# A change to a kernel

A Trainium2 kernel in raw Bass. Each change is traced through the code before it is run; then its result is given, and at the end why.

## The inputs

From the reference program:

~~~python
kernel_name = 'mk_conv_preact_d2_conv_nhwc128_1a83eb'
~~~

The reference program's inputs, by name, type and shape:

~~~text
x: float32 [4, 32, 128, 128]
L0_conv_norm1_w: float32 [1]
L0_conv_norm1_b: float32 [1]
L0_conv_Kcw: float32 [1, 32, 32, 17, 2]
L0_conv_Ksw: float32 [32, 1]
L0_conv_Qcw: float32 [1, 32, 32, 17, 2]
L0_conv_Qsw: float32 [32, 1]
L0_conv_Vcw: float32 [1, 32, 32, 17, 2]
L0_conv_Vsw: float32 [32, 1]
L0_conv_Pcw: float32 [32, 1, 64, 33, 2]
L0_conv_Psw: float32 [1, 32]
L0_conv_attn_w: float32 [1]
L0_conv_attn_b: float32 [1]
L0_conv_norm2_w: float32 [1]
L0_conv_norm2_b: float32 [1]
L0_conv_m0cw: float32 [1, 1, 64, 33, 2]
L0_conv_m0sw: float32 [1, 1]
L0_conv_m1cw: float32 [1, 1, 64, 33, 2]
L0_conv_m1sw: float32 [1, 1]
L0_conv_mon_w: float32 [1]
L0_conv_mon_b: float32 [1]
L1_conv_weight_real: float32 [32, 32, 128, 65]
L1_conv_weight_imag: float32 [32, 32, 128, 65]
~~~

## The kernel

This version passes the check below. Parts that the changes do not touch are left out, as marked.

~~~python
import math
import numpy as np
import concourse.bass as bass
from concourse import mybir
from contextlib import ExitStack
F32 = mybir.dt.float32
ALU = mybir.AluOpType
ACT = mybir.ActivationFunctionType
AX = mybir.AxisListType
NB, NT, NHD = 4, 32, 32
HH = WW = 128
NI = NB * NT
NG = 32
KW, KH = 33, 64
M2 = KW * KH
# ... lines 16 to 20 left out
NUN = 3 * RW + 1
NCH = NUN // 4
# ... lines 23 to 26 left out
KWF = WW // 2 + 1
CB = 2
NBLK = (KW + 1) // CB
MB = CB * KH
PB = 4
NCK = NHD // PB
# ... lines 33 to 37 left out
def constants():
# ... lines 39 to 48 left out
    tp = 2 * np.pi * np.outer(n, kp) / 128
# ... lines 50 to 107 left out
    even, odd = np.cos(th1), -np.sin(th1)
# ... lines 109 to 123 left out
def bc(ap, dim, n):
    v = ap.unsqueeze(dim)
    shape = list(v.shape)
    shape[dim] = n
    return v.broadcast_to(shape)
class Chain:
    def __init__(self, eng, sem):
        self.eng, self.sem, self.n = eng, sem, 0
    def link(self, ins):
        self.n += 1
        ins.then_inc(self.sem, 1)
        self.eng.wait_ge(self.sem, self.n)
# ... lines 136 to 161 left out
def build(nc, a, c, out):
# ... lines 163 to 169 left out
    POOL_K = (2, 4, 7)
    DVE_K = tuple(k for k in range(NCK) if k not in POOL_K)
    ND, NPL = len(DVE_K), len(POOL_K)
# ... lines 173 to 182 left out
    def sem(name):
        assert name not in names
        names.add(name)
        h = nc.alloc_semaphore(name=name)
        if name not in POOL_TRANSFERS:
            held.append(h)
        return h
    with top:
        def keep(name, shape):
            return top.enter_context(nc.sbuf_tensor(name, shape, F32))
# ... lines 193 to 197 left out
        ident = keep("ident", [128, 128])
# ... lines 199 to 208 left out
        mt = keep("mt", [128, NI])
        pa = keep("pa", [128, KW, 2, KH])
        def v1(name):
            i = vnames.setdefault(name, len(vnames))
            return vec[:, i:i + 1]
# ... lines 214 to 217 left out
        room = keep("room", [128, 4 * M2])
# ... lines 219 to 223 left out
        att = ExitStack()
        gt = att.enter_context(nc.sbuf_tensor("gt", [128, NCH, NHD], F32))
        qkb = att.enter_context(nc.sbuf_tensor("qkb", [128, NHD], F32))
        wvn = att.enter_context(nc.sbuf_tensor("wvn", [2 * NHD, 3, KW, KH], F32))
        with ExitStack() as p1:
            def sb(name, shape):
                return p1.enter_context(nc.sbuf_tensor(name, shape, F32))
            def pb(name, shape):
                return p1.enter_context(nc.psum_tensor(name, shape, F32))
# ... lines 233 to 262 left out
            pw = pb("pw", [128, 512])
# ... lines 264 to 293 left out
            def _(sp):
# ... lines 295 to 305 left out
                def spectra_back(b):
                    for q in s_xs:
                        sp.wait_ge(q, 16 * (GPB // 2) * (b + 1))
                    sp.dma_start(room[32 * b:32 * b + 32, 0:2 * M2], xs[32 * b:32 * b + 32].rearrange("i m k -> i (m k)")).then_inc(s_xt, 16)
# ... lines 310 to 327 left out
            def _(act):
# ... lines 329 to 347 left out
                root.serve(act, nc.scalar, v1("alpha"))
                dc = [0]
                def copy_w(b, u):
# ... lines 351 to 353 left out
                    act.activation(xst[:, u % 2], f2[u % 2][:, :].rearrange("m (i k) -> m i k", i=GI),
                                   ACT.Copy).then_inc(s_e2, 1)
# ... lines 356 to 359 left out
                def copy(b):
                    for u in range(GPB):
# ... lines 362 to 364 left out
                        act.activation(yb[:, u % 2], f1[u % 2][:, :].rearrange("w (i r k) -> w r i k", i=GI, r=2),
                                       ACT.Copy, scale=rt[:, 0, b:b + 1]).then_inc(s_dc, 1)
# ... lines 367 to 380 left out
            def _(pe):
# ... lines 382 to 391 left out
                for i in range(2):
                    for r in range(2):
                        o = 64 * (2 * i + r)
                        m = nc.tensor.matmul(pw[64:64 + KW, o:o + 64], mst[:, i, :, r], ident[64:128, 64:128], start=True, stop=True)
# ... lines 396 to 398 left out
                for i in range(3):
                    m = nc.tensor.transpose(pw[0:2 * RH, 32 * i:32 * i + 32],
                                            col[:, i].rearrange("n r h -> n (r h)"), ident[0:NHD, 0:NHD])
                m.then_inc(s_ct, 1)
                pe.wait_ge(s_cts, 1)
                nc.tensor.matmul(pw[0:NHD, 128:192], colt[:, 0, :], symr[:, :], start=True, stop=True)
                nc.tensor.matmul(pw[0:NHD, 192:256], colt[:, 1, :], symr[:, :], start=True, stop=True)
                nc.tensor.matmul(pw[0:NHD, 256:384], colt[:, 2, :], symv[:, :], start=True, stop=True).then_inc(s_sy, 1)
# ... lines 407 to 431 left out
                for ch in range(NCH):
                    m = nc.tensor.transpose(f1[0][:, 32 * ch:32 * ch + 32],
                                            gg[:, 4 * ch:4 * ch + 4].rearrange("n c h -> n (c h)"), ident[0:NHD, 0:NHD])
                m.then_inc(s_gt, 1)
            @block.vector
            def _(dve):
                ch = Chain(dve, s_c1)
# ... lines 439 to 458 left out
                ch.link(V.tensor_copy(rw[:, 0, :].rearrange("p (g q) -> p g q", q=4), bc(gs[:, 2, :], 2, 4)))
                V.tensor_copy(rw[:, 1, :].rearrange("p (g q) -> p g q", q=4), bc(gs[:, 3, :], 2, 4)).then_inc(s_rw, 1)
# ... lines 461 to 468 left out
                V.tensor_copy(mtr, pw[64:64 + KW, 0:256].rearrange("w (m r h) -> w m r h", m=2, r=2)).then_inc(s_mtr, 1)
                dve.wait_ge(s_ct, 1)
                V.tensor_copy(colt[:, :, :], pw[0:2 * RH, 0:96].rearrange("m (i n) -> m i n", i=3)).then_inc(s_cts, 1)
# ... lines 472 to 480 left out
                ch.link(V.reduce_sum(v1("alpha"), tmpg[:, 0, :], axis=AX.X))
                ch.link(V.tensor_scalar(v1("alpha"), v1("alpha"), 1.0 / NG, None, ALU.mult))
                root.rsqrt(dve, ch, V, v1("alpha"), v1("alpha"))
                dve.wait_ge(s_const, 16 * (len(kept) + len(SCALARS)))
                ch.link(V.tensor_tensor(v1("alpha"), v1("alpha"), scalar["norm1_w"], ALU.mult))
                ch.link(V.tensor_tensor(v1("beta"), v1("alpha"), v1("mean"), ALU.mult))
# ... lines 487 to 497 left out
                for i in range(2):
                    s = V.tensor_copy(kq[:, i, :, 0, :], pw[0:NHD, 128 + 64 * i:192 + 64 * i].rearrange("n (r h) -> n r h", r=2))
                ch.link(V.tensor_copy(vf[:, :, 0, :], pw[0:NHD, 256:384].rearrange("n (r h) -> n r h", r=2)))
# ... lines 501 to 521 left out
                ch.link(V.tensor_tensor(wt[:, 1], wt[:, 1], pr[:, 0], ALU.add))
                ch.link(V.tensor_scalar(vf[:, :, :, :], vf[:, :, :, :], psk, None, ALU.mult))
                V.tensor_tensor(wvn[0:NHD, 0], wt[:, 0], vf[:, 0], ALU.add)
                ch.link(V.tensor_tensor(wt[:, 1], wt[:, 1], vf[:, 1], ALU.add))
                V.tensor_tensor(wvn[0:NHD, 1], wt[:, 1], wvn[0:NHD, 0], ALU.subtract)
                V.tensor_tensor(wvn[0:NHD, 2], wvn[0:NHD, 0], wt[:, 1], ALU.add).then_inc(s_wt, 1)
                ch.link(V.tensor_tensor(qkb[:, :], rows[:, 0, :], rows[:, 1, :], ALU.mult))
                dve.wait_ge(s_gt, 1)
                s = V.tensor_tensor(gt[:, :, :], f1[0][:, 0:32 * NCH].rearrange("p (k n) -> p k n", k=NCH), bc(cm[:, :], 2, NHD), ALU.mult)
                ch.link(s)
        pt = att.enter_context(nc.sbuf_tensor("pt", [128, NCK, NI], F32))
        vsel = att.enter_context(nc.sbuf_tensor("vsel", [128, NCK, NT], F32))
        selk = att.enter_context(nc.sbuf_tensor("selk", [2 * NHD, NCK, 128], F32))
# ... lines 535 to 540 stand in the diff
            return MB if blk < NBLK - 1 else KH
        def load_block(sp, blk):
            u, m = blk % 2, width(blk)
            for b in range(NB):
                sp.dma_start(xb[:, u, 3 * b * m:3 * (b + 1) * m],
# ... lines 546 to 551 stand in the diff
            def pb(name, shape):
                return p2.enter_context(nc.psum_tensor(name, shape, F32))
# ... lines 554 to 561 stand in the diff
            z = room[:, 2 * M2:2 * M2 + 4096].rearrange("p (u b n s) -> p u b n s", u=2, b=NB, n=16)
            gram = sb("gram", [128, NT])
# ... lines 564 to 575 stand in the diff
            s_wvs = sem("value_weights_stored")
            s_wg = sem("gram_weights_loaded")
            s_xn = sem("region_columns_normed")
            s_xh = sem("other_columns_normed")
            s_fac = sem("region_factors_ready")
            s_fac2 = sem("negative_factors_ready")
            s_sum = sem("parts_summed")
            s_xns = sem("normed_spectrum_stored")
            s_c2 = sem("p2_vector_steps")
            s_t = sem("gram_chunk_transposed")
            s_tc = sem("gram_chunk_copied")
            s_tw = sem("gram_chunk_weighted")
# ... lines 588 to 590 left out
            s_rc = sem("region_chunk_copied")
            s_z, s_zg = sem("score_products_ready"), sem("gpsimd_score_products_ready")
# ... lines 593 to 596 left out
            s_pt = sem("probabilities_transposed")
            s_vp = sem("value_scalars_loaded")
            block = p2.enter_context(nc.Block())
            NZ = 2 * NCH
            NDV = 11
            def columns_of(k, v):
                return tp[k % 2 if v == 0 else 2][:, 0:NI]
            BESIDE = [2 if j < KW - NZ + 2 else 1 if j < NZ - 2 else 0 for j in range(NZ)]
# ... lines 605 to 608 left out
            def _(sp):
                sp.dma_start(wg[:, :], c["wg"]).then_inc(s_wg, 16)
                sp.dma_start(ny[:, :], c["ny"]).then_inc(s_wg, 16)
                sp.dma_start(dsel[:, :], c["dsel"]).then_inc(s_vp, 16)
                for i, n in enumerate(("Vsw", "Psw")):
                    sp.dma_start(vpc[:, i, :], bass.AP(a["L0_conv_" + n].tensor, 0, [[0, 128], [1, NHD]])).then_inc(s_vp, 16)
                for v in range(2):
                    sp.dma_start(selk[NHD * v:NHD * v + NHD, :, :], c["selk"].rearrange("n (k i) -> n k i", k=NCK)).then_inc(s_sel, 16)
                sp.wait_ge(s_xn, 1)
                sp.wait_ge(s_xh, 1)
                main = xns[0:(NBLK - 1) * NI * 3 * MB].rearrange("(q i r v h) -> i r v q h", q=NBLK - 1, r=3, v=CB, h=KH)
                tail = xns[(NBLK - 1) * NI * 3 * MB:].rearrange("(i r h) -> i r h", r=3, h=KH)
                for r in range(2):
                    for v in range(CB):
                        sp.dma_start(main[:, r + 1, v], xt[:, v:KW - 1:CB, r, :]).then_inc(s_xns, 16)
                    sp.dma_start(tail[:, r + 1], xt[:, KW - 1, r, :]).then_inc(s_xns, 16)
                sp.wait_ge(s_sum, 1)
                for v in range(CB):
                    sp.dma_start(main[:, 0, v], xsum[:, v:KW - 1:CB, :]).then_inc(s_xns, 16)
                sp.dma_start(tail[:, 0], xsum[:, KW - 1, :]).then_inc(s_xns, 16)
                full, rest = (NBLK - 1) * MB, KH
                sp.dma_start(wvn[NHD:2 * NHD].rearrange("n r w h -> n (r w h)"), wvn[0:NHD].rearrange("n r w h -> n (r w h)")).then_inc(s_wvs, 16)
                for n, k in enumerate(POOL_K):
                    heads = wvn[PB * k:PB * k + PB].rearrange("n r w h -> n r (w h)")
                    for r in range(3):
                        sp.dma_start(wv[:, 0:3 * NPL * full].rearrange("j (q n r m) -> j q n r m", q=NBLK - 1, n=NPL, r=3)[:, :, n, r],
                                     heads[:, r, 0:full].rearrange("j (q m) -> j q m", m=MB)).then_inc(s_wvs, 16)
                    sp.dma_start(wv[:, 3 * NPL * full:].rearrange("j (n r m) -> j n r m", n=NPL, r=3)[:, n], heads[:, :, full:]).then_inc(s_wvs, 16)
                sp.wait_ge(s_xns, 16 * 9)
                sp.wait_ge(s_wvs, 16 * (1 + 4 * NPL))
                sp.wait_ge(s_r, 2 * NCH)
                for blk in range(2):
                    load_block(sp, blk)
            @block.gpsimd
            def _(pool):
                pool.wait_ge(s_xn, 1)
                pool.wait_ge(s_xh, 1)
                nc.gpsimd.tensor_tensor(xsum[:, :, :], xt[:, :, 0, :], xt[:, :, 1, :], ALU.add).then_inc(s_sum, 1)
                for j in range(NZ):
                    k, half = j // 2, j % 2
                    pool.wait_ge(s_rc, 2 * k + 1)
                    wait(pool, s_zu, j - 1)
# ... lines 651 to 656 stand in the diff
                act.activation(xt[:, RW:KW], xt[:, RW:KW], ACT.Copy, scale=v1("alpha")).then_inc(s_xh, 1)
                act.wait_ge(s_fac, 1)
                act.activation(xr[:, 1, 0:RW], xr[:, 0, 0:RW], ACT.Copy)
                act.activation(xr[:, 1, RW:2 * RW], xr[:, 0, 2 * RW:3 * RW], ACT.Copy, scale=-1.0)
                act.activation(xr[:, 1, 2 * RW:3 * RW], xr[:, 0, RW:2 * RW], ACT.Copy, scale=-1.0).then_inc(s_fac2, 1)
                def region(k):
                    for v in range(2):
                        i = 2 * k + v
                        act.wait_ge(s_r, i + 1)
                        act.activation(xrm[:, v, k, :], columns_of(k, v), ACT.Copy).then_inc(s_rc, 1)
                def gram_copies(kw):
                    act.wait_ge(s_t, kw + 1)
                    wait(act, s_gr, kw - 1)
                    act.activation(xg[:, kw % 2, 0, :], tg[kw % 2][:, 0:NI], ACT.Copy).then_inc(s_tc, 1)
                    if kw < KW - 1:
                        act.activation(xg[:, kw % 2, 1, :], tg[kw % 2][:, 0:NI], ACT.Copy, scale=wg[:, kw:kw + 1]).then_inc(s_tw, 1)
                    else:
                        act.wait_ge(s_ny, 1)
                        act.activation(xg[:, kw % 2, 1, :], pny, ACT.Copy).then_inc(s_tw, 1)
                region(0)
                act.wait_ge(s_wg, 32)
                for j in range(NZ):
                    if j % 2 == 0 and j // 2 + 1 < NCH:
                        region(j // 2 + 1)
                    for kw in beside(j):
                        gram_copies(kw)
# ... lines 683 to 690 stand in the diff
                    for v in range(2):
                        wait(pe, s_rc, 2 * k + v - 1)
                        if v == 0:
                            wait(pe, s_z, 2 * k - 2)
                        nc.tensor.transpose(columns_of(k, v), xr[:, v, 4 * k:4 * k + 4].rearrange("p c h -> p (c h)"), ident[:, :]).then_inc(s_r, 1)
                def gram_transpose(kw):
                    wait(pe, s_tc, kw - 1)
                    wait(pe, s_tw, kw - 1)
                    nc.tensor.transpose(tg[kw % 2][:, 0:NI], xt[:, kw].rearrange("p r h -> p (r h)"), ident[:, :]).then_inc(s_t, 1)
                def gram_step(kw):
                    pe.wait_ge(s_tc, kw + 1)
                    if kw == KW - 1:
                        nc.tensor.matmul(pny, ny[:, :], xg[:, kw % 2, 0, :], start=True, stop=True).then_inc(s_ny, 1)
                    pe.wait_ge(s_tw, kw + 1)
                    nc.tensor.matmul(pgr[:, 0:NI], xg[:, kw % 2, 0, :], xg[:, kw % 2, 1, :],
                                     start=(kw == 0), stop=(kw == KW - 1)).then_inc(s_gr, 1)
                def scores(j):
                    k, half = j // 2, j % 2
                    pe.wait_ge(s_rc, 2 * k + 2)
                    pe.wait_ge(s_z, j + 1)
                    pe.wait_ge(s_zg, j + 1)
                    for b in range(NB):
                        m = nc.tensor.matmul(psc[32 * b:32 * b + 32, 512 * half:512 * half + 512],
                                             xrm[:, 1, k, 32 * b:32 * b + 32],
                                             z[:, j % 2, b].rearrange("p n s -> p (n s)"), start=(k == 0), stop=(k == NCH - 1))
                    m.then_inc(s_zu, 1)
                pe.wait_ge(s_fac, 1)
                pe.wait_ge(s_fac2, 1)
                region(0)
                pe.wait_ge(s_xn, 1)
                pe.wait_ge(s_xh, 1)
                for j in range(NZ):
                    if j % 2 == 0 and j // 2 + 1 < NCH:
                        region(j // 2 + 1)
                    for kw in beside(j):
                        gram_transpose(kw)
# ... lines 727 to 732 stand in the diff
                                            prob[:, k].rearrange("p s j -> p (s j)"), ident[:, :])
                    if k in (NCK // 2 - 1, NCK - 1):
                        m.then_inc(s_pt, 1)
            @block.vector
            def _(dve):
                ch = Chain(dve, s_c2)
                V = nc.vector
                dve.wait_ge(s_vp, 48)
                ch.link(V.tensor_tensor(vpc[:, 0, :], vpc[:, 0, :], vpc[:, 1, :], ALU.mult))
                heads = vpc[:, 0, :].rearrange("p (k j) -> p k j", j=PB)
                ch.link(V.tensor_tensor(heads, heads, bc(dsel[:, NT:NT + PB], 1, NCK), ALU.mult))
                ch.link(V.reduce_sum(vp[:, :], heads, axis=AX.X))
                V.tensor_tensor(vsel[:, :, :], bc(dsel[:, 0:NT], 1, NCK), bc(vp[:, :], 2, NT), ALU.mult)
                dve.wait_ge(s_xt, 16 * NB)
                ch.link(V.tensor_scalar(xt[:, 0:RW], xt[:, 0:RW], v1("alpha"), None, ALU.mult))
# ... lines 748 to 755 left out
                for j in range(NZ):
                    k, half = j // 2, j % 2
                    dve.wait_ge(s_rc, 2 * k + 1)
                    wait(dve, s_zu, j - 1)
                    w = gt[:, k, 16 * half:16 * half + NDV]
                    xx = columns_of(k, 0).rearrange("p (b s) -> p b s", b=NB)
                    V.tensor_tensor(z[:, j % 2, :, 0:NDV], bc(bc(w, 1, NB), 3, NT), bc(xx, 2, NDV), ALU.mult).then_inc(s_z, 1)
                dve.wait_ge(s_gr, KW)
                for b in range(NB):
                    s = V.tensor_copy(gram[32 * b:32 * b + 32, :], pgr[32 * b:32 * b + 32, 32 * b:32 * b + 32])
                ch.link(s)
                ch.link(V.tensor_tensor(sco[:, :, :], bc(qkb[:, :], 2, NT), bc(gram[:, :], 1, NHD), ALU.mult))
                dve.wait_ge(s_zu, NZ)
                ch.link(V.tensor_tensor(sco[:, :, :], sco[:, :, :], psc[:, :].rearrange("p (n s) -> p n s", n=NHD), ALU.add))
                ch.link(V.reduce_max(mx[:, :], sco[:, :, :], axis=AX.X))
                V.tensor_tensor(sco[:, :, :], sco[:, :, :], bc(mx[:, :], 2, NT), ALU.subtract).then_inc(s_mx, 1)
                dve.wait_ge(s_ex, 1)
                ch.link(V.reduce_sum(mx[:, :], ex[:, :, :], axis=AX.X))
# ... lines 774 to 781 stand in the diff
        def mix_tile(pe, t, pm, s_mm, s_mc, first):
            wait(pe, s_mc, t - first - 1)
            nc.tensor.matmul(pm[t % 2][:, :], mt[:, :], xa[:, t * 512:t * 512 + 512], start=True, stop=True).then_inc(s_mm, 1)
        def copy_mixed(act, t, pm, ms, sq, s_mm, s_mc, s_ms, s_sq, first):
            u, n = t % 2, t - first
            act.wait_ge(s_mm, n + 1)
            wait(act, s_ms[u], 16 * (n // 2))
            nc.scalar.activation(ms[:, u], pm[u][:, :], ACT.Identity, bias=v1("cbeta")).then_inc(s_mc, 1)
            act.wait_ge(s_mc, n + 1)
            act.dma_start(mixd.rearrange("i h w -> i (h w)")[:, t * 512:t * 512 + 512], ms[:, u]).then_inc(s_ms[u], 16)
            wait(act, s_sq, n)
            nc.scalar.activation(sq[:, :], ms[:, u], ACT.Square, accum_out=ssq[:, t:t + 1]).then_inc(s_sq, 1)
        with ExitStack() as p3:
            def sb(name, shape):
                return p3.enter_context(nc.sbuf_tensor(name, shape, F32))
# ... lines 797 to 828 stand in the diff
                    wait(sp, s_qp, NPL * (blk - 1))
# ... lines 830 to 835 stand in the diff
            def _(pool):
                for blk in range(NBLK):
                    m = width(blk)
# ... lines 839 to 848 stand in the diff
                        copy_mixed(act, t, pm, ms, sq, s_mm, s_mc, s_ms, s_sq, 0)
                    act.wait_ge(s_qpu, NPL * (blk + 1))
                    wait(act, s_ac, blk - 1)
                    act.activation(a0[:, u, 0:m], acc[u][:, 0:m], ACT.Copy).then_inc(s_a0, 1)
                for q in s_ms:
# ... lines 854 to 877 stand in the diff
                            qk, used = q2[:, t % 2], s_qpu
# ... lines 879 to 916 stand in the diff
                    first = a0[:, u, 0:m].rearrange("p (w h) -> p w h", h=KH)
                    up, down = (acc[u][:, r * m:r * m + m].rearrange("p (w h) -> p w h", h=KH) for r in (1, 2))
# ... lines 919 to 932 stand in the diff
                        wait(dve, s_qu, t - 1)
                        V.tensor_tensor(q1[:, t % 2, :, :, 0:m], bc(pw[t % 4][:, 0:3 * m].rearrange("p (r m) -> p r m", r=3), 2, NB), spectra(blk), ALU.mult).then_inc(s_q, 1)
                        if n == 1 and blk:
                            combine(blk - 1)
                combine(NBLK - 1)
        att.close()
        fac = ExitStack()
        c1b, c2b = (fac.enter_context(nc.sbuf_tensor(n, [128, NI], F32)) for n in ("c1b", "c2b"))
        qh = fac.enter_context(nc.sbuf_tensor("qh", [128, 128], F32))
        cols = fac.enter_context(nc.sbuf_tensor("cols", [128, 2, 4, 2, NI], F32))
        pair0 = cols[:, :, :, :, :].rearrange("p u q s i -> p (u q s i)").rearrange("p (v i w) -> p v i w", v=2, i=GI)
        ahead = ExitStack()
        mg5 = ahead.enter_context(nc.sbuf_tensor("mg5", [128, GPB, GI, WW], F32))
        mixr = mixd.rearrange("i h w -> h i w")
        DC = (slice(None), 0, 0, slice(0, 1))
        def mulv(ch, V, out, x_, y_):
            ch.link(V.tensor_tensor(out, x_, y_, ALU.mult))
        def product(ch, V, dst, src, t, lo, hi):
# ... lines 951 to 955 left out
            ch.link(V.tensor_tensor(dst[:, lo:hi], bc(wr, 2, 2), src[:, lo:hi], ALU.mult))
# ... lines 957 to 969 left out
        with ExitStack() as p4:
            def sb(name, shape):
                return p4.enter_context(nc.sbuf_tensor(name, shape, F32))
            def pb(name, shape):
                return p4.enter_context(nc.psum_tensor(name, shape, F32))
            zp = sb("zp4", [128, KW, 2, KH])
            fs = sb("fs4", [128, KW, 2, KH])
            t4 = sb("t4", [128, 2, 2, 9, KH])
            ta = sb("t4a", [128, 2, 9 * 2 * KH])
            cs = sb("cs4", [128, 2, 128])
            m0c = sb("m0c4", [128, 2, KH])
            dcm = sb("dcm4", [128, 128])
            en = sb("en4", [128, 24])
            dg = sb("dg4", [128, 3, NI])
            xt4 = room[:, 0:2 * M2]
            pmx = [pb(f"pmx{i}", [128, 512]) for i in range(3)]
            ps = [pb(f"ptr4_{i}", [128, 512]) for i in range(3)]
            psy = pb("psy4", [128, 512])
            pbc = pb("pbc4", [128, 512])
# ... lines 989 to 995 left out
            s_z, s_zp = sem("p4_products_ready"), sem("p4_spectrum_ready")
# ... lines 997 to 999 left out
            block = p4.enter_context(nc.Block())
# ... lines 1001 to 1010 left out
            def _(pe):
                def mixed(j):
# ... lines 1013 to 1016 left out
                    nc.tensor.matmul(pmx[j % 3][:, 0:128 * (hi - lo)], mt[:, :], xt4[:, 128 * lo:128 * hi], start=True, stop=True).then_inc(s_mx, 1)
                nc.tensor.transpose(psy[:, 0:128], pa[:, 0].rearrange("p r h -> p (r h)"), ident[:, :]).then_inc(s_sa, 1)
# ... lines 1019 to 1025 left out
                pe.wait_ge(s_z, 1)
                nc.tensor.transpose(psy[:, 256:384], zp[:, 0].rearrange("p r h -> p (r h)"), ident[:, :]).then_inc(s_sa, 1)
# ... lines 1028 to 1031 left out
                for q, chunks in enumerate(ROWS):
                    pe.wait_ge(s_zp, q + 1)
                    for j in chunks:
                        lo, hi = kw_of(j)
                        wait(pe, s_trc, n - 2)
                        for kw in range(lo, hi):
                            o = ps[n % 3][:, 128 * (kw - lo):128 * (kw - lo) + 128]
                            m = nc.tensor.matmul(o, zp[:, kw].rearrange("p r h -> p (r h)"), dg[:, 0, :], start=True, stop=(kw > 0))
                            if kw == 0:
                                pe.wait_ge(s_dc, 1)
                                nc.tensor.matmul(o, dcm[:, :], ident[:, :], start=False, stop=True)
# ... lines 1043 to 1049 left out
            def _(act):
# ... lines 1051 to 1068 left out
                def product_energy(g):
                    act.wait_ge(s_z, g + 1)
                    columns_energy("z", zp, g, 17)
                A.activation(v1("warm4"), ident[:, 0:1], ACT.Sqrt)
                act.wait_ge(s_sa, 1)
                A.activation(cs[:, 0], psy[:, 0:128], ACT.Copy).then_inc(s_cs, 1)
# ... lines 1075 to 1091 left out
                A.activation(cs[:, 1], psy[:, 256:384], ACT.Copy).then_inc(s_cs, 1)
# ... lines 1093 to 1102 left out
                for chunks in ROWS:
                    for j in chunks:
                        lo, hi = kw_of(j)
                        act.wait_ge(s_tr, n + 1)
                        A.activation(tt[:, lo:hi], ps[n % 3][:, 0:128 * (hi - lo)].rearrange("p (j i) -> p j i", i=NI), ACT.Copy).then_inc(s_trc, 1)
                        n += 1
                A.activation(v1("warm5"), ident[:, 0:1], ACT.Gelu)
                act.wait_ge(s_trc, NC4)
            @block.vector
            def _(dve):
                ch = Chain(dve, s_v4)
# ... lines 1114 to 1117 left out
                V.tensor_scalar(m0c[:, 0, 0:1], m0c[:, 0, 0:1], v1("cbeta"), None, ALU.add).then_inc(s_col, 1)
                def residual(j):
# ... lines 1120 to 1122 left out
                    V.tensor_tensor(fs[:, first:hi], pmx[j % 3][:, 128 * (first - lo):128 * (hi - lo)].rearrange("p (w r h) -> p w r h", r=2, h=KH), pa[:, first:hi], ALU.add).then_inc(s_fs, 1)
                e1, e2, ez, t, r = v1("e1"), v1("e2"), v1("ez"), v1("t"), v1("r")
                for g, (lo, hi) in enumerate(COLS):
# ... lines 1126 to 1136 left out
                    product(ch, V, zp, fs, t4[:, g % 2], lo, hi).then_inc(s_z, 1)
# ... lines 1138 to 1169 left out
                V.tensor_scalar(dg[:, 0, :], ident[:, :], r, None, ALU.mult).then_inc(s_dg, 1)
# ... lines 1171 to 1178 left out
                V.tensor_scalar(dg[:, 1, :], ident[:, :], v1("skg"), None, ALU.mult).then_inc(s_dg, 1)
                V.tensor_scalar(dg[:, 2, :], ident[:, :], g_, None, ALU.mult).then_inc(s_dg, 1)
# ... lines 1181 to 1192 left out
        def inverse_h(pe, b, u, ts, pz, s_ts, s_s1, s_z):
            g = GPB * b + u
            pe.wait_ge(s_ts, g + 1)
            wait(pe, s_z, g)
# ... lines 1197 to 1200 left out
        def inverse_w(pe, b, u, zs, pi, s_z, s_s2, s_add):
            g = GPB * b + u
            pe.wait_ge(s_z, g + 1)
# ... lines 1204 to 1210 left out
        with ExitStack() as p5:
            def sb(name, shape):
                return p5.enter_context(nc.sbuf_tensor(name, shape, F32))
            def pb(name, shape):
                return p5.enter_context(nc.psum_tensor(name, shape, F32))
# ... lines 1216 to 1221 left out
            odd = sb("odd5", [128, 2, GI, 32])
# ... lines 1223 to 1229 left out
            pw = pb("pw5", [2 * KW, GI * KH])
            pq = pb("pq5", [128, 512])
            s_ts, s_s1, s_z, s_s2 = sem("p5_spectra_staged"), sem("p5_rows_done"), sem("p5_rows_copied_back"), sem("p5_pixels_done")
# ... lines 1233 to 1241 left out
            def _(sp):
# ... lines 1243 to 1253 left out
                sp.dma_start(room[:, 2 * M2:4 * M2], bass.AP(mpl.tensor, 2 * M2, [[0, 128], [1, 2 * M2]])).then_inc(s_m1, 16)
# ... lines 1255 to 1279 left out
            def _(pe):
# ... lines 1281 to 1287 left out
                def forward_w(b, u):
# ... lines 1289 to 1291 left out
                    nc.tensor.matmul(pq[0:2 * KW, 0:32 * GI], fw2[:, :], odd[:, u % 2].rearrange("w i k -> w (i k)"), start=True, stop=True).then_inc(s_f3, 1)
                    nc.tensor.matmul(pw[:, 0:33 * GI], fw1[:, :], even[:, u % 2].rearrange("w i k -> w (i k)"), start=True, stop=True).then_inc(s_f2, 1)
# ... lines 1294 to 1308 left out
            def _(act):
                def rows_back(b, u):
# ... lines 1311 to 1313 left out
                    act.activation(zs[0:KP, u % 2], pz[0:KP, :].rearrange("m (i h) -> m i h", i=GI), ACT.Copy).then_inc(s_z, 1)
                def forward_copy(b, u):
# ... lines 1316 to 1320 left out
                    act.activation(odd[:, u % 2], v[:, :, 33:65], ACT.Copy).then_inc(s_e1, 1)
                def sines_copy(b, u):
# ... lines 1323 to 1325 left out
                    act.activation(sines[:, u % 2], pq[0:2 * KW, 0:32 * GI].rearrange("m (i k) -> m i k", i=GI), ACT.Copy).then_inc(s_sn, 1)
# ... lines 1327 to 1343 left out
            def _(dve):
                V = nc.vector
                V.memset(pz[32:64, :], 0.0).then_inc(s_pz, 1)
                def scale(b, u):
# ... lines 1348 to 1350 left out
                    V.tensor_tensor(pre[:, u % 2], mg[:, u], bc(c1b[:, bass.ds(g * GI, GI)], 2, WW), ALU.mult).then_inc(s_m5, 1)
# ... lines 1352 to 1381 left out
        with ExitStack() as p6:
            def sb(name, shape):
                return p6.enter_context(nc.sbuf_tensor(name, shape, F32))
            def pb(name, shape):
                return p6.enter_context(nc.psum_tensor(name, shape, F32))
# ... lines 1387 to 1397 left out
            s_z, s_en = sem("p6_products_ready"), sem("p6_energy_sums_done")
# ... lines 1399 to 1411 left out
            def _(pe):
                pe.wait_ge(s_z, 1)
                nc.tensor.transpose(psy[:, 0:128], zp[:, 0].rearrange("p r h -> p (r h)"), ident[:, :]).then_inc(s_sa, 1)
# ... lines 1415 to 1429 left out
            def _(act):
# ... lines 1431 to 1434 left out
                def product_energy(g, n):
                    lo, hi = max(COLS[g][0], 1), COLS[g][1]
                    act.wait_ge(s_z, g + 1)
                    squares(n, zp[:, lo:hi].rearrange("p w r h -> p (w r h)"), g, ROOT2)
                A.activation(v1("warm6"), ident[:, 0:1], ACT.Sqrt)
                A.activation(pa[:, :, :, :], pa[:, :, :, :], ACT.Copy, scale=v1("g")).then_inc(s_pg, 1)
                product_energy(0, 1)
                act.wait_ge(s_sa, 1)
                A.activation(cs[:, :], psy[:, 0:128], ACT.Copy).then_inc(s_cs, 1)
# ... lines 1444 to 1451 left out
                for chunks in ROWS:
                    for j in chunks:
                        lo, hi = kw_of(j)
                        act.wait_ge(s_tr, n + 1)
                        A.activation(tt[:, lo:hi], ps[n % 4][:, 0:128 * (hi - lo)].rearrange("p (j i) -> p j i", i=NI), ACT.Copy).then_inc(s_trc, 1)
# ... lines 1457 to 1459 left out
            def _(dve):
# ... lines 1461 to 1465 left out
                for g, (lo, hi) in enumerate(COLS):
# ... lines 1467 to 1469 left out
                    last.then_inc(s_z, 1)
# ... lines 1471 to 1479 left out
                    dve.wait_ge(s_z, g + 1)
# ... lines 1481 to 1509 left out
                V.tensor_scalar(dg[:, :], ident[:, :], c2, None, ALU.mult).then_inc(s_dg, 1)
# ... lines 1511 to 1517 left out
        with ExitStack() as p7:
            def sb(name, shape):
                return p7.enter_context(nc.sbuf_tensor(name, shape, F32))
            def pb(name, shape):
                return p7.enter_context(nc.psum_tensor(name, shape, F32))
# ... lines 1523 to 1530 left out
            s_ts, s_s1, s_z, s_s2 = sem("p7_spectra_staged"), sem("p7_rows_done"), sem("p7_rows_copied_back"), sem("p7_pixels_done")
# ... lines 1532 to 1571 left out
            def _(act):
                def stage(b, u):
                    g = GPB * b + u
                    wait(act, s_s1, g - 1)
                    act.activation(ts[:, u % 2], tt[:, :, bass.ds(g * GI, GI)], ACT.Copy).then_inc(s_ts, 1)
                def rows_back(b, u):
# ... lines 1578 to 1580 left out
                    act.activation(zs[0:KP, u % 2], pz[0:KP, :].rearrange("m (i h) -> m i h", i=GI), ACT.Copy).then_inc(s_z, 1)
                def forward_copy(b, u):
# ... lines 1583 to 1586 left out
                    act.activation(y1[:, bass.ds(g * GI, GI), 66:129], v[:, :, 65:128], ACT.Copy).then_inc(s_e1, 1)
# ... lines 1588 to 1626 left out
        with ExitStack() as p8:
            def sb(name, shape):
                return p8.enter_context(nc.sbuf_tensor(name, shape, F32))
            def pb(name, shape):
                return p8.enter_context(nc.psum_tensor(name, shape, F32))
# ... lines 1632 to 1744 left out
            def _(pe):
# ... lines 1746 to 1749 left out
                def spectrum(c_, u):
                    pe.wait_ge(s_col, c_ + 1)
                    for q in range(SL):
                        for j in range(2):
                            for s in range(2):
                                for p in range(2):
                                    for half in range(2):
                                        b = 2 * half + j
                                        at = KWF if s == 0 else (2 * KWF if p == 0 else 0)
# ... lines 1759 to 1814 left out
            def _(act):
# ... lines 1816 to 1831 left out
                for c_ in range(NCHK):
# ... lines 1833 to 1836 left out
                    act.activation(neg[:, c_ % 2].rearrange("p q b c w -> p q (b c) w"), mixed(c_)[:, :, 1].rearrange("p q b c w -> p q (b c) w"), ACT.Copy).then_inc(s_nc, 1)
                    if c_ + 2 < NCHK:
                        rows(c_ + 2)
                def rows_copy(b, u):
# ... lines 1841 to 1843 left out
                    act.activation(zz[:, u % 2], px[u % 2][:, :].rearrange("k (j e) -> k j e", j=GI), ACT.Copy).then_inc(s_hc, 1)
# ... lines 1845 to 1849 left out
            def _(dve):
# ... lines 1851 to 1861 left out
                V.tensor_scalar(mo[:, :, :], mo[:, :, :], 1.0 / NT, None, ALU.mult).then_inc(s_mo8, 1)
# ... lines 1863 to 1870 left out
                V.tensor_tensor(wbat[:, :, :], bc(wide[:, :], 1, NB), bc(gs[:, 2, :], 2, 4 * KWF), ALU.mult).then_inc(s_wb, 1)
                y0 = y1[:, :, 0].rearrange("w (b i) -> w b i", b=NB)
                V.tensor_tensor(y0, y0, bc(gs[:, 0, :], 2, NT), ALU.subtract).then_inc(s_b0, 1)
# ... lines 1874 to 1945 left out
~~~

## The check

Each version is built for the chip and then run in the instruction-level simulator with its race detector on. The run must end, and the outputs must be finite and agree with the reference within bounds. A version can fail by a data race, a semaphore race, a deadlock, NaN or inf, wrong values, a read of memory that it has not written, or a refusal by the build. The simulator fills memory that was never written with NaN and refuses most reads of bytes that still belong to an earlier tile.

## Change 1, to the kernel above

~~~diff
--- before.py
+++ after.py
@@ -535,6 +535,11 @@
         lead = att.enter_context(nc.sbuf_tensor("lead", [128, M2 + 2 * NUN * RH], F32))
         wb = lead[:, 0:2 * NPL * 3 * MB].rearrange("p (u m) -> p u m", u=2)
         xb = lead[:, 2 * NPL * 3 * MB:2 * (NPL + NB) * 3 * MB].rearrange("p (u m) -> p u m", u=2)
+        q2 = att.enter_context(nc.sbuf_tensor("q2", [128, 2, 3, NB, MB], F32))
+        q0 = room[:, 2 * M2 + 1024:2 * M2 + 1024 + 3 * NB * MB].rearrange("p (r b m) -> p r b m", r=3, b=NB)
+        pw = [att.enter_context(nc.psum_tensor(f"pw{i}", [128, 512], F32)) for i in range(4)]
+        s_w3 = sem("head_weights_spread")
+        s_q, s_qp = sem("vector_products_ready"), sem("gpsimd_products_ready")
         s_sel = sem("head_selection_loaded")
         s_blk = sems("block_loaded", 2)
         def width(blk):
@@ -546,6 +551,18 @@
                              bass.AP(xns.tensor, blk * NI * 3 * MB + b * NT * 3 * m, [[3 * m, NT], [0, PB], [1, 3 * m]])).then_inc(s_blk[u], 16)
             sp.dma_start(wb[:, u, 0:NPL * 3 * m],
                          bass.AP(wv.tensor, blk * NPL * 3 * MB, [[0, NT], [NPL * 3 * M2, PB], [1, NPL * 3 * m]])).then_inc(s_blk[u], 16)
+        def spectra(blk):
+            m = width(blk)
+            return xb[:, blk % 2, 0:NB * 3 * m].rearrange("p (b r m) -> p r b m", r=3, m=m)
+        def weights(blk, n):
+            m = width(blk)
+            return wb[:, blk % 2, 3 * n * m:3 * (n + 1) * m].rearrange("p (r m) -> p r m", r=3)
+        def spread(pe, t):
+            blk, k = t // ND, DVE_K[t % ND]
+            m = width(blk)
+            g = slice(NHD * (t % 2), NHD * (t % 2) + NHD)
+            nc.tensor.matmul(pw[t % 4][:, 0:3 * m].rearrange("p (r m) -> p r m", r=3), selk[g, k, :],
+                             wvn[g, :, CB * blk:CB * blk + m // KH, :].rearrange("n r w h -> n r (w h)"), start=True, stop=True).then_inc(s_w3, 1)
         with ExitStack() as p2:
             def sb(name, shape):
                 return p2.enter_context(nc.sbuf_tensor(name, shape, F32))
@@ -554,8 +571,8 @@
             xt = room[:, 0:2 * M2].rearrange("p (k z h) -> p k z h", k=KW, z=2)
             xsum = lead[:, 0:M2].rearrange("p (k h) -> p k h", k=KW)
             xr = lead[:, M2:M2 + 2 * NUN * RH].rearrange("p (v n h) -> p v n h", v=2, n=NUN)
-            dsel = sb("dsel", [128, NT + PB])
-            vpc = sb("vpc", [128, 2, NHD])
+            odd = room[:, 2 * M2 + 4096:4 * M2]
+            dsel, vpc = odd[:, 0:NT + PB], odd[:, 64:128].rearrange("p (r n) -> p r n", r=2)
             vp = sb("vp", [128, NCK])
             xrm = sb("xrm", [128, 2, NCH, NI])
             xg = sb("xg", [128, 2, 2, NI])
@@ -564,12 +581,12 @@
             wg = sb("wg", [128, KW])
             ny = sb("ny", [128, 128])
             sco = sb("sco", [128, NHD, NT])
-            ex = sb("ex", [128, NHD, NT])
+            ex = sco
             mx = sb("mx", [128, NHD])
-            prob = sb("prob", [128, NCK, NT, PB])
+            prob = room[:, 2 * M2:2 * M2 + 1024].rearrange("p (k s j) -> p k s j", k=NCK, s=NT)
             by_head = prob[:, :, :, :].rearrange("p k s j -> p k j s")
-            tp = [pb(f"tp{i}", [128, 512]) for i in range(3)]
-            tg = [pb(f"tg{i}", [128, 512]) for i in range(2)]
+            tp = pw[0:3]
+            tg = [pw[3], pb("tg1", [128, 512])]
             pgr = pb("pgr", [128, 512])
             psc = pb("psc", [128, 1024])
             pny = tp[2][:, NI:2 * NI]
@@ -651,6 +668,9 @@
                     w = gt[:, k, 16 * half + NDV:16 * half + 16]
                     xx = xrm[:, 0, k, :].rearrange("p (b s) -> p b s", b=NB)
                     nc.gpsimd.tensor_tensor(z[:, j % 2, :, NDV:16], bc(bc(w, 1, NB), 3, NT), bc(xx, 2, 16 - NDV), ALU.mult).then_inc(s_zg, 1)
+                pool.wait_ge(s_blk[0], 16 * (NB + 1))
+                for t in range(2):
+                    nc.gpsimd.tensor_tensor(q2[:, t], bc(weights(0, t), 2, NB), spectra(0), ALU.mult).then_inc(s_qp, 1)
             @block.scalar
             def _(act):
                 act.wait_ge(s_xt, 16 * NB)
@@ -683,8 +703,9 @@
                 act.wait_ge(s_mx, 1)
                 act.activation(ex[:, :, :], sco[:, :, :], ACT.Exp).then_inc(s_ex, 1)
                 act.wait_ge(s_ex, 1)
-                act.wait_ge(s_pt, 1)
-                act.activation(pt[:, 0:NCK // 2, :], psc[:, 0:512].rearrange("p (k i) -> p k i", i=NI), ACT.Copy)
+                for half in range(2):
+                    act.wait_ge(s_pt, half + 1)
+                    act.activation(pt[:, NCK // 2 * half:NCK // 2 * (half + 1), :], psc[:, 512 * half:512 * half + 512].rearrange("p (k i) -> p k i", i=NI), ACT.Copy)
             @block.tensor
             def _(pe):
                 def region(k):
@@ -727,6 +748,14 @@
                     scores(j)
                     for kw in beside(j):
                         gram_step(kw)
+                pe.wait_ge(s_sel, 32)
+                pe.wait_ge(s_wvs, 16 * (1 + 4 * NPL))
+                pe.wait_ge(s_z, NZ)
+                pe.wait_ge(s_rc, 2 * NCH)
+                pe.wait_ge(s_tc, KW)
+                pe.wait_ge(s_tw, KW)
+                for t in range(4):
+                    spread(pe, t)
                 pe.wait_ge(s_p, 1)
                 for k in range(NCK):
                     m = nc.tensor.transpose(psc[:, 128 * k:128 * k + 128],
@@ -774,8 +803,9 @@
                 ch.link(V.reciprocal(mx[:, :], mx[:, :]))
                 exk, mxk = ex[:, :, :].rearrange("p (k j) s -> p k j s", j=PB), mx[:, :].rearrange("p (k j) -> p k j", j=PB)
                 V.tensor_tensor(by_head, exk, bc(mxk, 3, NT), ALU.mult).then_inc(s_p, 1)
-                dve.wait_ge(s_pt, 2)
-                V.tensor_copy(pt[:, NCK // 2:NCK, :], psc[:, 512:1024].rearrange("p (k i) -> p k i", i=NI))
+                dve.wait_ge(s_w3, 1)
+                dve.wait_ge(s_blk[0], 16 * (NB + 1))
+                V.tensor_tensor(q0, bc(pw[0][:, 0:3 * MB].rearrange("p (r m) -> p r m", r=3), 2, NB), spectra(0), ALU.mult).then_inc(s_q, 1)
         NMX = HH * WW // 512
         MIXB = 2
         MIX3 = MIXB * (NBLK - 1)
@@ -797,32 +827,24 @@
             def pb(name, shape):
                 return p3.enter_context(nc.psum_tensor(name, shape, F32))
             q1 = sb("q1", [128, 2, 3, NB, MB])
-            q2 = sb("q2", [128, 2, 3, NB, MB])
             a0 = sb("a0", [128, 2, MB])
             at = sb("at", [128, NI])
             ms = sb("ms", [128, 2, 512])
             sq = sb("sq", [128, 512])
-            pw = [pb(f"pw{i}", [128, 512]) for i in range(4)]
             acc = [pb(f"acc{i}", [128, 512]) for i in range(2)]
             pm = [pb(f"pm{i}", [128, 512]) for i in range(2)]
             s_am, s_at = sem("skip_mixing_summed"), sem("skip_mixing_copied")
-            s_cb, s_mt, s_v3 = sem("mixed_offset_ready"), sem("mixing_matrix_ready"), sem("p3_vector_steps")
-            s_w3 = sem("head_weights_spread")
-            s_q, s_qp = sem("vector_products_ready"), sem("gpsimd_products_ready")
+            s_cb, s_mt = sem("mixed_offset_ready"), sem("mixing_matrix_ready")
+            s_az, s_cv = sem("skip_mixing_cleared"), sem("mixed_offset_copied")
             s_qu, s_qpu = sem("vector_products_used"), sem("gpsimd_products_used")
             s_a0, s_ac = sem("first_sums_copied"), sem("block_combined")
             s_mm = sem("images_mixed")
             s_mc = sem("mixed_images_copied")
             s_ms = sems("mixed_images_stored", 2)
             s_sq = sem("squares_summed")
-            MIX_AT = (3, 6)
+            MIX_AT, MIX_FIRST = (3, 6), (5, 6)
+            FIRST_ORDER = (0, 2, 4, 1, 3, 5, 6, 7)
             block = p3.enter_context(nc.Block())
-            def spectra(blk):
-                m = width(blk)
-                return xb[:, blk % 2, 0:NB * 3 * m].rearrange("p (b r m) -> p r b m", r=3, m=m)
-            def weights(blk, n):
-                m = width(blk)
-                return wb[:, blk % 2, 3 * n * m:3 * (n + 1) * m].rearrange("p (r m) -> p r m", r=3)
             @block.sync
             def _(sp):
                 for blk in range(2, NBLK):
@@ -830,6 +852,7 @@
                     wait(sp, s_q, ND * (blk - 1))
                     load_block(sp, blk)
                     if blk == 2:
+                        sp.wait_ge(s_qu, 1)
                         sp.dma_start(room[:, 0:2 * M2], xs.rearrange("i m k -> i (m k)")).then_inc(s_x4, 16)
                         sp.dma_start(room[:, 2 * M2:4 * M2], bass.AP(mpl.tensor, 0, [[0, 128], [1, 2 * M2]])).then_inc(s_m0, 16)
             @block.gpsimd
@@ -839,10 +862,21 @@
                     pool.wait_ge(s_blk[blk % 2], 16 * (NB + 1) * (blk // 2 + 1))
                     for n in range(NPL):
                         t = NPL * blk + n
+                        if t < 2:
+                            continue
                         wait(pool, s_qpu, t - 1)
                         nc.gpsimd.tensor_tensor(q2[:, t % 2, :, :, 0:m], bc(weights(blk, n), 2, NB), spectra(blk), ALU.mult).then_inc(s_qp, 1)
             @block.scalar
             def _(act):
+                act.wait_ge(s_am, 1)
+                act.wait_ge(s_az, 1)
+                for b in range(NB):
+                    i = slice(32 * b, 32 * b + 32)
+                    m = act.activation(at[i, i], pm[0][i, i], ACT.Copy)
+                m.then_inc(s_at, 1)
+                act.wait_ge(s_cb, 1)
+                act.activation(v1("cbeta"), pm[1][:, 0:1], ACT.Copy).then_inc(s_cv, 1)
+                act.wait_ge(s_cv, 1)
                 for blk in range(NBLK):
                     u, m = blk % 2, width(blk)
                     for t in range(MIXB * blk, min(MIX3, MIXB * blk + MIXB)):
@@ -854,24 +888,18 @@
                     act.wait_ge(q, 16 * MIX3 // 2)
             @block.tensor
             def _(pe):
-                def spread(t):
-                    blk, k = t // ND, DVE_K[t % ND]
-                    m = width(blk)
-                    g = slice(NHD * (t % 2), NHD * (t % 2) + NHD)
-                    nc.tensor.matmul(pw[t % 4][:, 0:3 * m].rearrange("p (r m) -> p r m", r=3), selk[g, k, :],
-                                     wvn[g, :, CB * blk:CB * blk + m // KH, :].rearrange("n r w h -> n r (w h)"), start=True, stop=True).then_inc(s_w3, 1)
-                pe.wait_ge(s_sel, 32)
-                for t in range(4):
-                    spread(t)
-                for b in range(NB):
-                    i = slice(32 * b, 32 * b + 32)
-                    for k in range(NCK):
-                        m = nc.tensor.matmul(pm[0][i, i], vsel[:, k, :], pt[:, k, i], start=(k == 0), stop=(k == NCK - 1))
-                m.then_inc(s_am, 1)
+                def skip_mixing():
+                    for b in range(NB):
+                        i = slice(32 * b, 32 * b + 32)
+                        for k in range(NCK):
+                            m = nc.tensor.matmul(pm[0][i, i], vsel[:, k, :], pt[:, k, i], start=(k == 0), stop=(k == NCK - 1))
+                    m.then_inc(s_am, 1)
                 for blk in range(NBLK):
                     u, m = blk % 2, width(blk)
                     wait(pe, s_ac, blk - 1)
-                    for k in range(NCK):
+                    order = range(NCK) if blk else FIRST_ORDER
+                    mix_at = MIX_AT if blk else MIX_FIRST
+                    for k in order:
                         if k in POOL_K:
                             t = NPL * blk + POOL_K.index(k)
                             pe.wait_ge(s_qp, t + 1)
@@ -879,38 +907,31 @@
                         else:
                             t = ND * blk + DVE_K.index(k)
                             pe.wait_ge(s_q, t + 1)
-                            qk, used = q1[:, t % 2], s_qu
+                            qk, used = q1[:, t % 2] if t else q0, s_qu
                         for b in range(NB):
                             rows = slice(32 * b, 32 * b + 32)
                             e = nc.tensor.matmul(acc[u][rows, 0:3 * m].rearrange("p (r m) -> p r m", r=3), pt[:, k, rows], qk[:, :, b, 0:m],
-                                                 start=(k == 0), stop=(k == NCK - 1))
+                                                 start=(k == order[0]), stop=(k == order[-1]))
                         e.then_inc(used, 1)
-                        if blk == 0 and k == 1:
+                        if blk == 0 and k == 4:
+                            skip_mixing()
+                        if blk == 0 and k == 3:
                             pe.wait_ge(s_at, 1)
                             nc.tensor.matmul(pm[1][:, 0:1], at[:, :], v1("beta"), start=True, stop=True).then_inc(s_cb, 1)
-                        if blk == 0 and k == MIX_AT[0]:
+                        if blk == 0 and k == mix_at[0]:
                             pe.wait_ge(s_mt, 1)
                         if k in DVE_K and t % 2 == 1:
                             for n in (t + 3, t + 4):
                                 if n < ND * NBLK:
-                                    spread(n)
-                        if k in MIX_AT[:MIXB] and MIXB * blk < MIX3:
-                            mix_tile(pe, MIXB * blk + MIX_AT.index(k), pm, s_mm, s_mc, 0)
+                                    spread(pe, n)
+                        if k in mix_at[:MIXB] and MIXB * blk < MIX3:
+                            mix_tile(pe, MIXB * blk + mix_at.index(k), pm, s_mm, s_mc, 0)
             @block.vector
             def _(dve):
                 V = nc.vector
-                ch = Chain(dve, s_v3)
-                def skip_mixing():
-                    dve.wait_ge(s_am, 1)
-                    for b in range(NB):
-                        i = slice(32 * b, 32 * b + 32)
-                        m = V.tensor_copy(at[i, i], pm[0][i, i])
-                    m.then_inc(s_at, 1)
                 def mixing_matrix():
                     dve.wait_ge(s_at, 1)
-                    V.scalar_tensor_tensor(mt[:, :], at[:, :], v1("alpha"), ident[:, :], ALU.mult, ALU.add)
-                    dve.wait_ge(s_cb, 1)
-                    V.tensor_copy(v1("cbeta"), pm[1][:, 0:1]).then_inc(s_mt, 1)
+                    V.scalar_tensor_tensor(mt[:, :], at[:, :], v1("alpha"), ident[:, :], ALU.mult, ALU.add).then_inc(s_mt, 1)
                 def combine(blk):
                     u, m = blk % 2, width(blk)
                     dve.wait_ge(s_a0, blk + 1)
@@ -919,14 +940,14 @@
                     dst = pa[:, CB * blk:CB * blk + m // KH]
                     V.tensor_tensor(dst[:, :, 1], up, first, ALU.add)
                     V.tensor_tensor(dst[:, :, 0], first, down, ALU.subtract).then_inc(s_ac, 1)
-                ch.link(V.memset(at[:, :], 0.0))
+                V.memset(at[:, :], 0.0).then_inc(s_az, 1)
                 for blk in range(NBLK):
                     u, m = blk % 2, width(blk)
                     for n in range(ND):
                         t = ND * blk + n
-                        if t == 1:
-                            skip_mixing()
-                        if t == 2:
+                        if t == 0:
+                            continue
+                        if t == 4:
                             mixing_matrix()
                         dve.wait_ge(s_w3, t + 1)
                         dve.wait_ge(s_blk[u], 16 * (NB + 1) * (blk // 2 + 1))
~~~

### Trace

1. Hunks in order.
- Att level: `q2`, four banks `pw`, and `s_w3`, `s_q`, `s_qp` move before p2. `q0` is a view of `room`.
- `spectra`, `weights` and `spread` move up.
- p2 tensors: `dsel` and `vpc` go into `room`; `ex = sco`; `prob` goes into `room`; `tp = pw[0:3]`, `tg[0] = pw[3]`.
- gpsimd p2: products t=0,1 into `q2`.
- scalar p2: both halves of `pt`.
- tensor p2: six waits, then `spread` 0..3.
- vector p2: the `s_pt` wait and copy are replaced by product 0 into `q0`.
- p3: `s_v3` goes; `s_az` and `s_cv` are new; `MIX_FIRST`, `FIRST_ORDER`. sync gains a wait on `s_qu`. gpsimd skips t<2. scalar copies `at` and `cbeta`. tensor is reordered. vector loses both copies, and `s_mt` moves onto the `mt` write.

2. Sizes. `4 * c` units of 32 rows filling 128 columns give RH=32; NCH is NUN//4. ND=5, NPL=3, NCK=8, NBLK=17, MB=128, M2=2112. `room` has 8448 columns. `xt` is 0..4224, `z` 4224..8320, `odd` 8320..8448 (`dsel` 36 columns, `vpc` 64..128), `prob` 4224..5248 and `q0` 5248..6784. All lie in bounds, and `prob`, `q0` and `odd` are mutually disjoint.

3. Do `prob` and `q0` overwrite live `z`? The vector engine passes `dve.wait_ge(s_zu, NZ)` before either write. Each `s_zu` follows a matmul that waited for `s_z` and `s_zg`, so every `z` read and write is over.

4. PSUM in p2: `pw` 4 + `tg1` 1 + `pgr` 1 + `psc` 2 = 8 banks. In p3: 4 + 2 + 2 = 8. Both fit exactly. SBUF in p2 grows by 12288 B and shrinks by 144+256+4096+4096 B, a net 3696 B; in p3 the net is nil.

5. Does `spread` 0..3 overwrite banks still being read? Readers of `tp[0]`/`tp[1]` are the scalar copies (`s_rc` to 2*NCH) and the vector products (`s_z` to NZ). `tp[2]` is read by scalar under `s_rc`, and its `pny` part by the last `s_tw`. `tg[0]` is read under `s_tc` and `s_tw`. All are waited for at full count. The operands are covered by `s_sel` 32 (two DMAs) and `s_wvs` 16*13 (1 + 3*(3+1) DMAs).

6. Product 0: `s_w3` ≥ 1 covers `pw[0]`; `s_blk[0]` ≥ 80 covers the five DMAs of block 0. One tensor input is in PSUM and the output is in SBUF, legal for vector. The gpsimd products read and write SBUF only, after the same 80. The block loads wait for `s_xns` and `s_r`, so `xsum` and `xr` in `lead` are finished with.

7. `ex = sco` makes Exp in place over an identical pattern, after `s_mx`; the sum waits for `s_ex`. The scalar copies of `pt` wait for `s_pt` 1 and 2, so bank 1 of `psc` is read only after all eight transposes. That replaces the removed vector wait.

8. p3 counts. `FIRST_ORDER` 0,2,4,1,3,5,6,7 gives vector t = 0,1,2,3,4 and gpsimd t = 0,1,2, both ascending, so `s_qu` and `s_qpu` name the right slots. The gpsimd t=2 waits for `s_qpu` 1, slot 0. Vector t=2 waits for `s_qu` 1 and t=3 for 2. `start` falls on k=0 and `stop` on k=7. In block 1, t=5..9 and k is natural order. In block 16, m=64 and t ends at 84; `n < ND * NBLK` bounds the spreads.

9. Spreads: after t=1 (k=1), spreads 4 and 5 go into `pw[0]` and `pw[1]`. `s_q` ≥ 2 shows both were read, product 0 included. After t=3, 6 and 7 follow likewise. The reload of `xb` slot 0 waits for `s_q` 5 and `s_qp` 3, still the right totals. The DMA over `room` now waits for `s_qu` 1, which closes the read of `q0`.

10. Is there a cycle? The tensor queue issues skip mixing after k=4, scalar raises `s_at` after `s_am` and `s_az`, and the tensor queue waits for `s_at` after k=3. Vector reaches `mixing_matrix` at t==4, after product 3, and needs only `s_at`. The tensor queue waits for `s_mt` after k=5, whose operand is product 3. No cycle appears.

11. `pm[0]`: scalar reads the diagonal blocks and raises `s_at` on the last. Mix tile 0 is written at k=5, after the tensor queue's `pe.wait_ge(s_at, 1)`. Ordered.

12. `pm[1]`: the tensor queue writes `pm[1][:, 0:1]` with `s_cb`. Scalar then reads it: `act.activation(v1("cbeta"), pm[1][:, 0:1], ACT.Copy).then_inc(s_cv, 1)`. At k=6, `mix_tile` with t=1 writes all of `pm[1]`, 512 columns, one bank. What makes that write wait for the read? Its own guard is `wait(pe, s_mc, t - first - 1)`, a count of 0, which holds nothing back. `s_cv` is waited for only by scalar itself.

13. Can another chain carry the order? Before the removal, vector copied `cbeta` and raised `s_mt` on that copy, so `pe.wait_ge(s_mt, 1)` covered the read. Now `s_mt` sits on `V.scalar_tensor_tensor(mt...)`, which waits only for `s_at`, raised by scalar before it even waits for `s_cb`. Between k=3 and k=6 the tensor queue waits for `s_q` 4, `s_mt` 1, `s_q` 5; the vector products behind them wait for `s_w3`, `s_blk`, `s_qu`. None depends on `s_cv` or on `s_mc` ≥ 1. The chain is open.

14. The two accesses are a scalar read and a tensor write of the same bank and the same column 0. The Trainium skill's PSUM page says engines must be semaphore-guarded by bank and quadrant, and that the hardware does not arbitrate. In typical timing the short scalar copy finishes first, so the values would probably be right; the missing order remains. From tile 2 on, `s_mc` ≥ 1 lies after `s_cv` in scalar's own queue, so only tile 1 is exposed.

15. Weighing: memory reuse, counts, PSUM capacity and wait order in p2 close on printed lines; for SBUF only the net growth was worked out. The one open place in the order is `pm[1]`: mix tile 1 against the `cbeta` read, with nothing between them on any engine. No deadlock or unwritten read is met before it. The forecast is that the race detector reports an unordered read and write of `pm[1]`.

Verdict before the run: it fails with a data race (chance of passing: 7 in 100).

### Result

The version failed with a data race.

~~~text
PsumBankConflict: PSUM bank conflict (core 0): PE WRITE(pm1) and the earlier Activation READ(pm1) both use PSUM bank 7, partitions 0-31, and nothing orders them: the earlier instruction is Activation instruction #221 and engine PE is only synchronized with Activation instructions through #220.
Prior Instruction I-1973 : ACT Activation wait:S[mixed_offset_ready]>=1 out=[dt.float32@vec_set+3:[[64, 128], [1, 1]]] in=[dt.float32@pm1_set:[[512, 128], [1, 1]], 0, 1, 0] func=ActivationFunctionType.Copy  update:S[mixed_offset_copied]++1
Current Instruction I-2324 :  PE Matmult out=[dt.float32@pm1_set:[[512, 128], [1, 512]]] in=[dt.float32@yall_set+512:[[16384, 128], [1, 512]], dt.float32@mt_set:[[128, 128], [1, 128]]] start_tensor_calc=True stop_tensor_calc=True tile_size=(128, 128) tile_position=(0, 0)  update:S[images_mixed]++1
~~~

## Trying a fix

Step 12 found this: Activation #221, `I-1973`, is its `cbeta` read of `pm1`, raising `mixed_offset_copied`; PE's `I-2324` is mix tile 1, writing bank 7, and PE knows Activation only through #220. PE must wait for `s_cv` before that tile; no other printed place shows the slip.

~~~diff
--- before.py
+++ after.py
@@ -919,4 +919,6 @@
                             pe.wait_ge(s_at, 1)
                             nc.tensor.matmul(pm[1][:, 0:1], at[:, :], v1("beta"), start=True, stop=True).then_inc(s_cb, 1)
+                        if blk == 0 and k == mix_at[1]:
+                            pe.wait_ge(s_cv, 1)
                         if blk == 0 and k == mix_at[0]:
                             pe.wait_ge(s_mt, 1)
~~~

At `k` = 6 the tensor queue now waits for the completed `cbeta` read before tile 1 overwrites `pm[1]`. `s_cv` rises once, behind `s_cb`, which this queue issued at `k` = 3, so the wait closes no cycle. No count or space total changes. The remaining risk is a later fault that the first conflict hid; the `q0`, `q2` and `s_at` orders hold on the printed lines, so passing is likely. Chance of passing: 90 in 100.

The patched version passed the check.

The run confirms that the simulator's check finds no order missing once `pe.wait_ge(s_cv, 1)` stands before mix tile 1; the patched version was not run on a chip. The patch cures the fault and keeps every part of the change. Tile 1 gives up only its overlap with the `cbeta` copy, which was the fault; tile 0 waits for nothing new. A vector wait for `s_cv` before the `mt` product would also reach tile 1 through `s_mt`, but was not run.

## Why change 1 failed

The deciding rule stands in the Trainium skill's PSUM page: accesses by two engines to one bank and quadrant must be ordered by a semaphore. Before the change, vector made the `cbeta` copy and raised `s_mt` on it, so `pe.wait_ge(s_mt, 1)` covered the read. A chip is exposed too: the page says an overlap raises `PSUM_COLLISION` with mostly wrong data read. Whether the two would overlap in time there was not run.

The trace in hindsight. The forecast was right. Steps 12 and 13 decided it and hold: a guard of count 0 on tile 1, and `s_mt` no longer tied to the `cbeta` read. Step 2 infers RH=32 from printed shapes, as its defining line is left out; step 12 takes the helper `wait` at a count of 0 as holding nothing, its body being left out, and the message bears this out. Step 14's "would probably be right" is a timing guess, not run. The pass of the patched version agrees, for the simulator, with what steps 3 to 11 closed: reuse of `room`, PSUM space, the `spread` waits and the absence of a cycle.

To carry over. When a PSUM read moves to another engine and the semaphore that used to follow it stays with a different instruction, trace whether the next writer of that bank still waits for anything raised after the read, above all for first tiles whose own guard has a count of 0.
